# A change to a kernel

A Trainium2 kernel in raw Bass. Each change is traced through the code before it is run; then its result is given, and at the end why.

## The inputs

From the reference program:

~~~python
kernel_name = 'mk_sandwich_d1_jaxref_r4_b49a8e'
~~~

The reference program's inputs, by name, type and shape:

~~~text
L0_attn_input_tensor: float32 [8, 1024, 256]
L0_attn_Wx: float32 [512, 256]
L0_attn_Wz: float32 [512, 256]
L0_attn_conv_w: float32 [512, 1, 4]
L0_attn_conv_b: float32 [512]
L0_attn_Wb: float32 [512, 512]
L0_attn_Wc: float32 [512, 512]
L0_attn_Wdt: float32 [8, 512]
L0_attn_b_dt: float32 [8]
L0_attn_log_a: float32 [8]
L0_attn_d_param: float32 [8]
L0_attn_gn_w: float32 [512]
L0_attn_gn_b: float32 [512]
L0_attn_Wout: float32 [256, 512]
L0_ffn_w1: float32 [1024, 256]
L0_ffn_b1: float32 [1024]
L0_ffn_w2: float32 [256, 1024]
L0_ffn_b2: float32 [256]
~~~

## The kernel

This version passes the check below. Parts that the changes do not touch are left out, as marked.

~~~python
from contextlib import ExitStack
import concourse.bass as bass
from concourse import mybir
F32 = mybir.dt.float32
F16 = mybir.dt.float16
ALU = mybir.AluOpType
ACT = mybir.ActivationFunctionType
AX_X = mybir.AxisListType.X
AX_XY = mybir.AxisListType.XY
P = 128
NB, T, D = 8, 1024, 256
INNER, HEADS, HD, NS = 512, 8, 64, 64
# ... lines 13 to 15 left out
BLK = 512
NJ = T // BLK
NQ = BLK // P
KD = D // P
KI = INNER // P
HP = P // HD
# ... lines 22 to 30 left out
PARTS = P // (NQ * HEADS)
HALF = P // 2
# ... lines 33 to 44 left out
def latest(*counts):
    return [c for c in counts if not any(d[0] is c[0] and d.rest > c.rest for d in counts)]
class Signal:
    def __init__(self, sem, each, step=1):
        self.sem, self.each, self.step = sem, each, step
    def count(self, t, n):
        return Count(self.sem, t.b, self.each * self.step, ((t.d + 1) * self.each + n) * self.step)
    def prime(self, eng):
        eng.sem_inc(self.sem, self.each * self.step)
class Ring:
# ... lines 55 to 57 left out
        for n, key in enumerate(keys):
# ... lines 59 to 61 left out
        self.read = {}
    def bank(self, key):
        return self.tensors[self.place[key][0]]
    def full_sem(self, key):
        return self.full_sems[self.place[key][0]]
    def full(self, t, key):
        k, m = self.place[key]
        if self.freed is not None:
            return Count(self.full_sems[k], 0, 0, self.once[k] + m + 1)
        return Count(self.full_sems[k], t.b, self.each[k], self.once[k] + (t.d + 1) * self.each[k] + m + 1)
    def empty(self, t, key):
        k, m = self.place[key]
        if m == 0 and self.freed is not None:
            return self.freed[k]
        of = self.last_use(k) if m == 0 else [x for x in self.keys if self.place[x] == (k, m - 1)][0]
        signal, n = self.read[of]
        if t is None:
            return signal, n
        return signal.count(t.ago(1) if m == 0 else t, n)
# ... lines 81 to 136 left out
def mamba_sandwich_kernel(nc, x, Wx, Wz, conv_w, conv_b, Wb, Wc, Wdt, b_dt, log_a, d_param, gn_w, gn_b,
                          Wout, w1, b1, w2, b2, out):
    ctx = ExitStack()
    with ctx:
        def sb(name, shape, dt=F32):
            return ctx.enter_context(nc.sbuf_tensor(name, shape, dt))
        def sem(name):
            return ctx.enter_context(nc.semaphore(name))
        ident = sb("ident", [P, P])
        upto = sb("upto", [P, P])
        after = sb("after", [P, P])
        ident_h = sb("ident_h", [P, P], F16)
        past = sb("past", [P, P], F16)
        ones = sb("ones", [P, P])
        head_mean = sb("head_mean", [P, P])
# ... lines 152 to 157 stand in the diff
        WxT = [sb(f"WxT{i}", [P, KD, INNER], F16) for i in range(2)]
        WzT = [sb(f"WzT{i}", [P, KD, INNER], F16) for i in range(2)]
        WbT = [sb(f"WbT{i}", [P, KI, HEADS * NS], F16) for i in range(2)]
        WcT = [sb(f"WcT{i}", [P, KI, HEADS * NS], F16) for i in range(2)]
        WdtT = [sb(f"WdtT{i}", [P, KI, HEADS], F16) for i in range(2)]
# ... lines 163 to 187 left out
        yT = sb("yT", [P, KI, T])
# ... lines 189 to 198 left out
        da = da_wide[:, 0, :]
        decays = sb("decays", [P, NQ * (HEADS + KI)])
        to_end = decays[:, 0:NQ * HEADS].rearrange("p (q h) -> p q h", q=NQ)
        over_chunk = decays[:, NQ * HEADS:NQ * (HEADS + KI)].rearrange("p (q c) -> p q c", q=NQ)
        cum_hi = sb("cum_hi", [P, P], F16)
# ... lines 204 to 209 stand in the diff
        bt = [sb(f"bt{r}", [P, HEADS * NS]) for r in range(2)]
        Cd = [sb(f"Cd{r}", [P, KI, P]) for r in range(2)]
        state = sb("state", [P, KI, HD])
        LNS = ("in", "mid", "ff", "end")
# ... lines 214 to 234 left out
        Wb_in, Wc_in = zs[:, :, 0:INNER], zs[:, :, INNER:2 * INNER]
# ... lines 236 to 241 left out
        before = [("Wx", k) for k in range(KD)] + [("Wz", k) for k in range(KD)]
# ... lines 243 to 246 left out
        def uses(kind, *at):
            if kind in ("xT", "xi", "z", "B", "C", "dt", "cums", "sums", "Wo", "H", "O"):
                return [(kind, *at)]
            if kind == "front":
                return [*[("seg", *at, g) for g in range(HP)], ("X", *at), ("Bt", *at), ("E", *at)]
# ... lines 252 to 258 stand in the diff
        own_keys, tail_keys, in_keys = [], [], []
        for who, kind, *at in turn_steps(False, False):
            (tail_keys if who == "tail" else in_keys if kind in ("xT", "cums", "sums") else own_keys).extend(uses(kind, *at))
        in_keys.sort(key=lambda key: (key[1], ("xT", "cums", "sums").index(key[0]), key))
        last_keys = [key for _, kind, *at in last_tail() for key in uses(kind, *at)]
# ... lines 264 to 280 left out
        def full(t, key):
            return ring_of(t, key).full(t, key)
        def empty(t, key):
            return ring_of(t, key).empty(t, key)
        def bank(t, key):
            return ring_of(t, key).bank(key)
        def full_sem(t, key):
            return ring_of(t, key).full_sem(key)
        masks_zero = sem("masks_zero")
        masks_made = sem("masks_made")
        picks = sem("picks")
        ends_set = sem("ends_set")
        arrived = {w: sem(f"arrived_{w}") for w in ("Wx", "Wz", "Wb", "Wc", "Wdt", "Wout", "w1", "w2", "vectors")}
# ... lines 294 to 302 left out
        NCH = NJ * NQ
# ... lines 304 to 333 left out
        seg_exp = Signal(sem("seg_exp"), NCH * HP)
        mt_out = Signal(sem("mt_out"), NCH * HP)
        xdt_out = Signal(sem("xdt_out"), NCH)
        xdw_out = Signal(sem("xdw_out"), NCH)
        bt_out = Signal(sem("bt_out"), NCH)
        E_out = Signal(sem("E_out"), NCH)
        Cd_out = Signal(sem("Cd_out"), NCH)
        YI_done = Signal(sem("YI_done"), NCH)
# ... lines 342 to 348 stand in the diff
        gn_rs = Signal(sem("gn_rs"), 1)
        yn_out = Signal(sem("yn_out"), NJ * 2 * KI)
        g_out = Signal(sem("g_out"), KI)
        g_late = Signal(sem("g_late"), (2 * NJ - 1) * KI)
# ... lines 353 to 366 left out
        x_v = x.rearrange("b (j q p) d -> b j p q d", j=NJ, p=P)
        out_v = out.rearrange("b (j q p) d -> b j p q d", j=NJ, p=P)
        VECTORS = 8 + HP
        MASKS_ZERO, MASKS_MADE = 8, HP + 4
# ... lines 371 to 376 stand in the diff
            return ap.rearrange("p (h n) -> p h n", h=HEADS)
        def before_block(t, j):
            return (t.ago(1), NJ - 1) if j == 0 else (t, j - 1)
        def two_before(t, n):
            m = (n - 2) % NCH
# ... lines 382 to 385 left out
        read = {("gn",): (gn_step, 3)}
        for j in range(NJ):
# ... lines 388 to 390 left out
            for c in range(KI):
                for name, signal in (("xi", tap_out), ("z", z_read), ("B", B_out), ("C", C_out)):
                    read[(name, j, c)] = signal, j * KI + c + 1
            read[("dt", j)] = dt_step, j * DT + 1
            read[("cums", j)] = cum_split, j + 1
# ... lines 396 to 407 stand in the diff
                read[("Wo", j, m)] = mid_out, j * NQ + 2 * m + 2
                read[("O", j, m)] = y2_scaled, j * NQ // 2 + m + 1
        for r in (*rings, final):
            r.read = read
        last_uses = [(read[r.last_use(k)], Batch(batches[id(r)], -1)) for r in rings for k in range(len(r.tensors))]
# ... lines 413 to 421 left out
            run(turn_steps(False, True), NB - 1, handlers)
            run(last_tail(), NB, handlers)
        block = ctx.enter_context(nc.Block())
        @block.sync
# ... lines 426 to 431 stand in the diff
            def rows(view, t, j):
                return view[bass.ds(t.number(), 1), j].rearrange("a p q d -> p (a q) d")
            def load_x(t, j):
                sp.wait_ge(*xn_made.count(t.ago(1), (j + 1) * NQ))
                sp.dma_start(xt[j][:, :, :], rows(x_v, t, j)).then_inc(x_in[j].sem, 16)
            def load_u(t, j):
                sp.wait_ge(*stored[j].count(t.ago(1), 1))
                sp.dma_start(u[j][:, :, :], rows(x_v, t, j)).then_inc(u_in[j].sem, 16)
            def store(t, j):
                sp.wait_ge(*o_out.count(t, (j + 1) * NQ))
                sp.dma_start(rows(out_v, t, j), u[j][:, :, :]).then_inc(stored[j].sem, 16)
            load_x(Batch(0), 0)
# ... lines 444 to 451 stand in the diff
                load("w1", w1_in, w1.rearrange("(m p) d -> p m d", p=P))
                load("vectors", taps[:, :, :], conv_w.rearrange("(c p) o k -> p c (o k)", p=P))
                load("vectors", conv_bias[:, :], conv_b.rearrange("(c p) -> p c", p=P))
                load("vectors", gnw[:, :], gn_w.rearrange("(c p) -> p c", p=P))
# ... lines 456 to 483 left out
        def _(pool):
# ... lines 485 to 489 left out
            for g in range(HP):
                pool.memset(head_mean[g * HD:(g + 1) * HD, g * HD:(g + 1) * HD], 1.0 / HD).then_inc(masks_made, 1)
# ... lines 492 to 512 left out
            def add_input(t, j):
                pool.wait_ge(*u_in[j].count(t, 1))
                for i in range(NQ):
                    pool.wait_ge(*mid_out.count(t, j * NQ + i + 1))
                    pool.tensor_tensor(u[j][:, i, :], u[j][:, i, :], un[:, i, :], ALU.add).then_inc(u_out.sem, 1)
            def add_bias(t, j, m):
# ... lines 519 to 521 left out
                pool.tensor_tensor(v, v, b2_row[:, None, :].to_broadcast([P, 2, D]), ALU.add).then_inc(y2_out.sem, 1)
# ... lines 523 to 527 left out
            def gate(t, j, m):
                n = 2 * j + m
                for c in range(KI if n else 0):
                    at = slice(n * BLK // 2, (n + 1) * BLK // 2)
                    pool.wait_ge(*yn_out.count(t, n * KI + c + 1))
                    pool.tensor_tensor(yT[:, c, at], yT[:, c, at], zs[:, c, at], ALU.mult).then_inc(g_late.sem, 1)
            def front(t, j, q):
                n = ch(j, q)
                if n == 0:
                    pool.wait_ge(*YI_done.count(t.ago(1), NCH))
                    pool.wait_ge(*st_out.count(t.ago(1), NCH))
                    pool.sem_inc(state_seen, 1)
                    pool.memset(state[:, :, :], 0.0).then_inc(st_zero.sem, 1)
                pool.wait_ge(*xdt_out.count(t, n + 1))
                if q == 0:
                    pool.wait_ge(*decays_out.count(t, j + 1))
                s, sj, sq = two_before(t, n)
                pool.wait_ge(*full(s, ("St", sj, sq)))
                pool.tensor_tensor(xdw[n % 2][:, :, :], xdt[n % 2][:, :, :], per_head(to_end[:, q, :]), ALU.mult)\
                    .then_inc(xdw_out.sem, 1)
                pool.wait_ge(*E_out.count(t, n + 1))
                pool.wait_ge(*C_out.count(t, (j + 1) * KI))
                pool.tensor_tensor(Cd[n % 2][:, :, :], Cd[n % 2][:, :, :], CT[:, :, q * P:(q + 1) * P], ALU.mult)\
                    .then_inc(Cd_out.sem, 1)
            def carry(t, j, q):
                n = ch(j, q)
                pool.wait_ge(*YI_done.count(t, n + 1))
                if n == 0:
                    pool.wait_ge(*st_zero.count(t, 1))
                else:
                    pool.wait_ge(*st_out.count(t, n))
                pool.tensor_tensor(state[:, :, :], state[:, :, :],
                                   over_chunk[:, q, :, None].to_broadcast([P, KI, HD]), ALU.mult).then_inc(st_scaled.sem, 1)
            handlers = {
                "in_stat": inverse_root("in"), "mid_stat": inverse_root("mid"), "ff_stat": inverse_root("ff"),
                "end_root": inverse_root("end"), "gn_root": head_root, "mid_norm": add_input,
# ... lines 564 to 570 stand in the diff
            pool.wait_ge(ends_set, 2)
            pool.tensor_scalar(of_target[HALF:P, :, :], pair_mask[HALF:P, :, :], -1.0, None, ALU.mult)\
                .then_inc(ends_set, 1)
            pool.wait_ge(ends_set, 3)
# ... lines 575 to 580 stand in the diff
        def _(act):
            for s in (xh_hi, halo, xi_out, tap_out, xs_out, z_read, zs_out, sh_hi, C_out, dt_act, cum_high, decays_out,
                      skip_out, seg_exp, bt_out, E_out, yn_out, uh_hi, hf_out):
                s.prime(act)
            def high_half(dst, key):
                act.wait_ge(*setup.full(None, key))
                nc.scalar.activation(dst, setup.bank(key)[:, :], ACT.Copy, scale=SW).then_inc(w_split, 1)
# ... lines 588 to 595 left out
            act.wait_ge(*setup.full(None, ("Wdt", 0)))
            nc.scalar.activation(WdtT[0][:, :, :], setup.bank(("Wdt", 0))[:, 0:KI * HEADS].rearrange("p (k h) -> p k h", k=KI),
                                 ACT.Copy, scale=SW).then_inc(w_split, 1)
            for k in range(KI // 2):
                act.wait_ge(*setup.full(None, ("Wout", k)))
                nc.scalar.activation(WoutT[:, 2 * k:2 * k + 2, :], setup.bank(("Wout", k))[:, :].rearrange("p (k n) -> p k n", k=2),
                                     ACT.Copy).then_inc(act_set, 1)
            for f in range(KF // 2):
                act.wait_ge(*setup.full(None, ("w2", f)))
                nc.scalar.activation(sign2T[:, 2 * f:2 * f + 2, :], setup.bank(("w2", f))[:, :].rearrange("p (k n) -> p k n", k=2),
                                     ACT.Sign).then_inc(act_set, 1)
            for k in range(KD):
                for m in range(2):
                    act.wait_ge(*setup.full(None, ("w1", k, m)))
                    nc.scalar.activation(sign1T[:, k, m * 512:(m + 1) * 512], setup.bank(("w1", k, m))[:, :],
                                         ACT.Sign).then_inc(act_set, 1)
            act.wait_ge(arrived["vectors"], 16 * VECTORS)
# ... lines 613 to 617 left out
            def input_high(t, j, k):
                s, sj = before_block(t, j)
                act.wait_ge(*full(t, ("xT", j, k)))
                act.wait_ge(*full(s, ("z", sj, KI - 1)))
                nc.scalar.activation(xh[0][:, k, :], bank(t, ("xT", j, k))[:, :], ACT.Copy).then_inc(xh_hi.sem, 1)
            def project_x(t, j, c):
# ... lines 624 to 630 left out
                act.wait_ge(*full(t, ("xi", j, c)))
# ... lines 632 to 660 left out
            def x_high(t, j, c):
                act.wait_ge(*xs_out.count(t, j * KI + c + 1))
                if c == 0:
                    s, sj = before_block(t, j)
                    act.wait_ge(*full(s, ("C", sj, KI - 1)))
# ... lines 666 to 672 left out
            def skip_term(t, j):
                act.wait_ge(*xs_out.count(t, (j + 1) * KI))
                act.wait_ge(*full(t.ago(1), ("Wo", j, NQ // 2 - 1)))
# ... lines 676 to 678 left out
            def project_c(t, j, c):
                s, sj = before_block(t, j)
                for need in latest(full(t, ("C", j, c)), full(s, ("S", sj, NQ - 1, HP - 1))):
                    act.wait_ge(*need)
                if c == 0:
                    act.wait_ge(*Cd_out.count(s, (sj + 1) * NQ))
                nc.scalar.activation(CT[:, c, :], bank(t, ("C", j, c))[:, :], ACT.Copy, scale=1.0 / (SW * SX))\
                    .then_inc(C_out.sem, 1)
            def cum_top(t, j):
                s, sj = before_block(t, j)
                act.wait_ge(*full(t, ("cums", j)))
                act.wait_ge(*cum_split.count(s, sj + 1))
                nc.scalar.activation(cum_hi[:, :], bank(t, ("cums", j))[:, 0:P], ACT.Copy).then_inc(cum_high.sem, 1)
            def decay_exp(t, j):
                act.wait_ge(*full(t, ("sums", j)))
                s, sj = before_block(t, j)
                act.wait_ge(*st_scaled.count(s, (sj + 1) * NQ))
                act.wait_ge(*xdw_out.count(s, (sj + 1) * NQ))
                nc.scalar.activation(decays[:, :], bank(t, ("sums", j))[:, 0:NQ * (HEADS + KI)], ACT.Exp)\
                    .then_inc(decays_out.sem, 1)
            def front(t, j, q):
# ... lines 700 to 706 stand in the diff
                act.wait_ge(*full(t, ("Bt", j, q)))
                nc.scalar.activation(bt[n % 2][:, :], bank(t, ("Bt", j, q))[:, :], ACT.Copy).then_inc(bt_out.sem, 1)
                act.wait_ge(*full(t, ("E", j, q)))
                act.wait_ge(*YI_done.count(s, ch(sj, sq) + 1))
                nc.scalar.activation(Cd[n % 2][:, :, :].rearrange("p c t -> p (c t)"), bank(t, ("E", j, q))[:, :],
                                     ACT.Exp).then_inc(E_out.sem, 1)
# ... lines 713 to 719 left out
            def middle_high(t, j):
                s, sj = before_block(t, j)
                for k in range(KD):
                    for need in latest(full(t, ("uT", j, k)), full(s, ("H", sj, KF - 1))):
                        act.wait_ge(*need)
                    nc.scalar.activation(uh[0][:, k, :], bank(t, ("uT", j, k))[:, :], ACT.Copy).then_inc(uh_hi.sem, 1)
            def hidden(t, j, f):
                act.wait_ge(*full(t, ("H", j, f)))
# ... lines 728 to 736 left out
        def _(dve):
# ... lines 738 to 792 left out
            def step_mid(t, j):
                s = j * DT
                dve.wait_ge(*dt_act.count(t, j * 2 + 1))
                nc.vector.tensor_scalar(one_e[:, :, :], exp_v[:, :, :], 1.0, None, ALU.add).then_inc(dt_step.sem, 1)
# ... lines 797 to 801 left out
            def step_out(t, j):
                s = j * DT
                dve.wait_ge(*dt_act.count(t, j * 2 + 2))
                nc.vector.scalar_tensor_tensor(out=dt_raw[:, :, :], in0=v_dt[:, :, :], scalar=0.0, in1=log_u[:, :, :],
                                               op0=ALU.max, op1=ALU.add).then_inc(dt_step.sem, 1)
                dve.wait_ge(*dt_step.count(t, s + 6))
                nc.vector.tensor_tensor(dt_t[:, :, :], dt_raw[:, :, :], e_rest[:, :, :], ALU.add).then_inc(dt_step.sem, 1)
# ... lines 809 to 813 left out
                dve.wait_ge(*full(p, ("sums", pj)))
# ... lines 815 to 817 left out
            def project_b(t, j, c):
                s, sj = before_block(t, j)
                for need in latest(full(t, ("B", j, c)), full(s, ("S", sj, NQ - 1, HP - 1))):
                    dve.wait_ge(*need)
# ... lines 822 to 825 left out
            def decay_ends(t, j):
# ... lines 827 to 832 left out
                dve.wait_ge(*full(s, ("E", sj, NQ - 1)))
                nc.vector.tensor_tensor(of_target[0:HALF, :, :], cum[0:HALF, None, :].to_broadcast([HALF, KI, P]),
                                        pair_mask[0:HALF, :, :], ALU.mult).then_inc(ends_made.sem, 1)
                nc.vector.tensor_tensor(
                    of_source[HALF:P, :, :, :].rearrange("p q g s -> p (q g) s"),
                    cum[HALF:P, None, :].to_broadcast([HALF, NQ * HP, P]),
                    chunk_mask[HALF:P, :, :, :].rearrange("p q g s -> p (q g) s"), ALU.mult).then_inc(ends_made.sem, 1)
            def front(t, j, q):
# ... lines 841 to 847 stand in the diff
                                        ALU.mult).then_inc(xdt_out.sem, 1)
            def score(t, j, q):
                n = ch(j, q)
                for g in range(HP):
                    dve.wait_ge(*full(t, ("S", j, q, g)))
                    dve.wait_ge(*seg_exp.count(t, n * HP + g + 1))
                    v = mt[n % 2][:, g].rearrange("p c t -> p (c t)")
                    nc.vector.tensor_tensor(v, bank(t, ("S", j, q, g))[:, :], v, ALU.mult).then_inc(mt_out.sem, 1)
            def carry(t, j, q):
                n = ch(j, q)
                dve.wait_ge(*full(t, ("St", j, q)))
                dve.wait_ge(*st_scaled.count(t, n + 1))
                nc.vector.tensor_tensor(state[:, :, :], state[:, :, :],
                                        bank(t, ("St", j, q))[:, 0:KI * HD].rearrange("p (c n) -> p c n", c=KI),
# ... lines 862 to 875 stand in the diff
            def head_moments(t):
                dve.wait_ge(*gn_st.count(t, NJ * 2 * KI))
                dve.sem_inc(stats_seen, 1)
                for c in range(KI):
# ... lines 880 to 884 left out
                nc.vector.tensor_tensor(gn_mom[:, :, 1], gn_mom[:, :, 1], gn_sq[:, :], ALU.add).then_inc(gn_step.sem, 1)
            def head_variance(t):
                dve.wait_ge(*full(t, ("gn",)))
# ... lines 888 to 893 left out
                nc.vector.scalar_tensor_tensor(out=gn_var[:, :], in0=gn_head[:, :, 1], scalar=EPS, in1=gn_msq[:, :],
                                               op0=ALU.add, op1=ALU.subtract).then_inc(gn_step.sem, 1)
# ... lines 896 to 902 left out
            def gate(t, j, m):
                for c in range(0 if j or m else KI):
                    at = slice(0, BLK // 2)
                    dve.wait_ge(*yn_out.count(t, c + 1))
                    nc.vector.tensor_tensor(yT[:, c, at], yT[:, c, at], zs[:, c, at], ALU.mult).then_inc(g_out.sem, 1)
            def attention_tile(t, j, i):
                return bank(t, ("Wo", j, i // 2))[:, (i % 2) * D:(i % 2 + 1) * D]
            def middle_stats(t, j):
                statistics("mid", t, j, lambda i: attention_tile(t, j, i),
                           lambda i: dve.wait_ge(*full(t, ("Wo", j, i // 2))))
            def middle_norm(t, j):
                s, sj = before_block(t, j)
                dve.wait_ge(*full(s, ("uT", sj, KD - 1)))
# ... lines 916 to 928 left out
            def hidden_split(t, j, f):
                n = j * KF + f
                dve.wait_ge(*hf_out.count(t, n + 1))
                if f == 0:
                    s, sj = before_block(t, j)
                    dve.wait_ge(*full(s, ("O", sj, NQ // 2 - 1)))
# ... lines 935 to 938 left out
            def ffn_out(t, j, m):
# ... lines 940 to 942 left out
                dve.wait_ge(*full(t, ("O", j, m)))
# ... lines 944 to 954 left out
            handlers = {
# ... lines 956 to 958 left out
                "carry": carry, "back": back, "head_stat": head_stats, "gn_sum": head_moments, "gn_root": head_variance,
                "gn_fold": head_fold, "gate": gate, "mid_stat": middle_stats, "mid_norm": middle_norm,
                "ff_stat": ff_stats, "ff_norm": ff_norm, "uT": middle_low, "H": hidden_split, "O": ffn_out,
                "end_stat": end_stats, "end_norm": end_norm}
            dve.wait_ge(masks_made, MASKS_MADE)
            nc.vector.tensor_reduce(of_pair[:, :], ident[:, :].rearrange("p (a c g) -> p c a g", c=KI, g=HP), AX_XY,
                                    ALU.add).then_inc(picks, 1)
            for q in range(NQ):
# ... lines 967 to 972 stand in the diff
            halves = {"Wx": WxT, "Wz": WzT, "Wb": WbT, "Wc": WcT}
            for n, key in enumerate(lows[:-1]):
                w, k = halves[key[0]], key[1]
# ... lines 976 to 983 left out
            dve.wait_ge(arrived["w2"], 16)
            nc.vector.tensor_reduce(alpha2[:, :], w2_in, AX_X, ALU.add, apply_absolute_value=True).then_inc(dve_set, 1)
# ... lines 986 to 990 left out
            dve.wait_ge(arrived["vectors"], 16 * VECTORS)
            nc.vector.tensor_scalar(last_tap[:, :], taps[:, :, TAPS - 1], 1.0 / SW, None, ALU.mult).then_inc(dve_set, 1)
            dve.wait_ge(*setup.full(None, ("alpha2", 0)))
# ... lines 994 to 996 left out
            dve.wait_ge(arrived["w1"], 16)
            nc.vector.tensor_reduce(alpha1[:, :], w1_in, AX_X, ALU.add, apply_absolute_value=True).then_inc(dve_set, 1)
            dve.wait_ge(dve_set, 4)
            nc.vector.tensor_scalar(alpha1[:, :], alpha1[:, :], 1.0 / D, None, ALU.mult).then_inc(dve_set, 1)
# ... lines 1001 to 1007 stand in the diff
            pe.wait_ge(masks_made, MASKS_MADE)
            pe.wait_ge(masks_zero, MASKS_ZERO)
            rings[2].prime(pe)
            def turn_weights(key, parts, id_=None):
                if setup.place[key][1]:
                    pe.wait_ge(*setup.empty(None, key))
                for n, part in enumerate(parts):
                    rows, w = part.shape[0], setup.bank(key)
                    mm = nc.tensor.transpose(w[:, n * rows:(n + 1) * rows], part, ident[0:rows, 0:rows])
                mm.then_inc(setup.full_sem(key), 1)
            def cols(k):
                return slice(k * P, (k + 1) * P)
            for name, w in (("Wx", Wx_in), ("Wz", Wz_in)):
                pe.wait_ge(arrived[name], 16)
# ... lines 1022 to 1028 stand in the diff
            turn_weights(("Wdt", 0), [Wdt_in[:, cols(k)] for k in range(KI)])
            pe.wait_ge(arrived["Wout"], 16)
            for k in range(KI // 2):
                turn_weights(("Wout", k), [Wout_in[:, m, cols(2 * k + kk)] for kk in range(2) for m in range(KD)])
            pe.wait_ge(arrived["w2"], 16)
            for f in range(KF // 2):
                turn_weights(("w2", f), [w2_in[:, m, cols(2 * f + ff)] for ff in range(2) for m in range(KD)])
            pe.wait_ge(arrived["w1"], 16)
# ... lines 1037 to 1040 left out
            pe.wait_ge(*setup.empty(None, ("alpha2", 0)))
            for k in range(KD):
                mm = nc.tensor.matmul(setup.bank(("alpha2", 0))[:, cols(k)], alpha2_wide[k], ident[:, :],
                                      start=True, stop=True)
            mm.then_inc(setup.full_sem(("alpha2", 0)), 1)
# ... lines 1046 to 1051 left out
            def split_product(t, key, w, v, n, m, ready=None):
                pe.wait_ge(*empty(t, key))
                terms = [(k, i, h) for k in range(n) for i, h in ((0, 0), (1, 0), (0, 1))]
                for a, (k, i, h) in enumerate(terms):
                    if ready and i == h == 0:
                        pe.wait_ge(*ready(k))
                    mm = nc.tensor.matmul(bank(t, key)[:, :], w[i][:, k, cols(m)], v[h][:, k, :], start=(a == 0),
                                          stop=(a == len(terms) - 1))
                mm.then_inc(full_sem(t, key), 1)
            def turn_tokens(t, name, j, k, src, made):
                key = (name, j, k)
                pe.wait_ge(*empty(t, key))
                for i in range(NQ):
                    if k == 0:
                        pe.wait_ge(*made.count(t, j * NQ + i + 1))
                    mm = nc.tensor.transpose(bank(t, key)[:, cols(i)], src[:, i, cols(k)], ident[:, :])
                mm.then_inc(full_sem(t, key), 1)
# ... lines 1069 to 1076 left out
            def step_size(t, j):
                key = ("dt", j)
                for need in latest(empty(t, key), sh_lo.count(t, (j + 1) * KI)):
                    pe.wait_ge(*need)
                terms = [(k, i, h) for k in range(KI) for i, h in ((0, 0), (1, 0), (0, 1))]
                for q in range(NQ):
                    for a, (k, i, h) in enumerate(terms):
                        mm = nc.tensor.matmul(bank(t, key)[:, q * HEADS:(q + 1) * HEADS], sh[h][:, k, cols(q)],
                                              WdtT[i][:, k, :], start=(a == 0), stop=(a == len(terms) - 1))
                mm.then_inc(full_sem(t, key), 1)
# ... lines 1087 to 1091 left out
            def running_sums(t, j):
                key = ("cums", j)
                pe.wait_ge(*dt_step.count(t, (j + 1) * DT))
                pe.wait_ge(*empty(t, key))
                nc.tensor.matmul(bank(t, key)[:, 0:P], da_wide[:, :, :].rearrange("p a n -> p (a n)"), upto[:, :],
                                 start=True, stop=True).then_inc(full_sem(t, key), 1)
            def decay_sums(t, j):
                key = ("sums", j)
                pe.wait_ge(*empty(t, key))
# ... lines 1101 to 1107 stand in the diff
                if q == 0:
                    pe.wait_ge(*ends_made.count(t, (j + 1) * 2))
                for g in range(HP):
                    key = ("seg", j, q, g)
                    pe.wait_ge(*empty(t, key))
                    nc.tensor.matmul(bank(t, key)[:, :], ident_h[:, :], past[:, None, :].to_broadcast([P, KI, P]),
                                     start=True, stop=False)
                    nc.tensor.matmul(bank(t, key)[:, :], of_source[:, q, g, :],
                                     of_target[:, :, :].rearrange("p c t -> p (c t)"), start=False, stop=True)\
                        .then_inc(full_sem(t, key), 1)
                for name, src in (("X", xs), ("Bt", BT)):
                    key = (name, j, q)
                    for need in latest(empty(t, key), B_out.count(t, (j + 1) * KI), C_out.count(t, (j + 1) * KI)):
                        pe.wait_ge(*need)
                    for c in range(KI):
                        mm = nc.tensor.transpose(bank(t, key)[:, cols(c)], src[:, c, cols(q)], ident[:, :])
# ... lines 1124 to 1130 stand in the diff
                for g in range(HP):
                    pe.wait_ge(*empty(t, ("S", j, q, g)))
# ... lines 1133 to 1139 stand in the diff
                            mm.then_inc(full_sem(t, key), 1)
# ... lines 1141 to 1170 stand in the diff
                nc.tensor.matmul(bank(t, ("gn",))[:, 0:2 * KI], head_mean[:, :],
                                 gn_mom[:, :, :].rearrange("p c s -> p (c s)"), start=True, stop=True)\
                    .then_inc(full_sem(t, ("gn",)), 1)
            def attention_out(t, j, m):
# ... lines 1175 to 1177 left out
                pe.wait_ge(*empty(t, key))
                for i in (2 * m, 2 * m + 1):
                    for c in range(KI):
                        mm = nc.tensor.matmul(bank(t, key)[:, (i % 2) * D:(i % 2 + 1) * D],
                                              yT[:, c, (j * NQ + i) * P:(j * NQ + i + 1) * P], WoutT[:, c, :],
                                              start=(c == 0), stop=(c == KI - 1))
                mm.then_inc(full_sem(t, key), 1)
# ... lines 1185 to 1187 left out
            def hidden(t, j, f):
                key = ("H", j, f)
                for need in latest(empty(t, key), uh_lo.count(t, (j + 1) * KD)):
                    pe.wait_ge(*need)
                terms = [(k, i) for k in range(KD) for i in range(2)]
                for a, (k, i) in enumerate(terms):
                    mm = nc.tensor.matmul(bank(t, key)[:, :], sign1T[:, k, cols(f)], uh[i][:, k, :],
                                          start=(a == 0), stop=(a == len(terms) - 1))
                mm.then_inc(full_sem(t, key), 1)
            def ffn_out(t, j, m):
                key = ("O", j, m)
                pe.wait_ge(*empty(t, key))
                for i in (2 * m, 2 * m + 1):
                    terms = [(f, p) for f in range(KF) for p in range(2)]
                    for a, (f, p) in enumerate(terms):
                        if i == p == 0:
                            pe.wait_ge(*hh_lo.count(t, j * KF + f + 1))
                        mm = nc.tensor.matmul(bank(t, key)[:, (i % 2) * D:(i % 2 + 1) * D], hh[p][:, f, cols(i)],
                                              sign2T[:, f, :], start=(a == 0), stop=(a == len(terms) - 1))
                mm.then_inc(full_sem(t, key), 1)
# ... lines 1208 to 1229 left out
~~~

## The check

Each version is built for the chip and then run in the instruction-level simulator with its race detector on. The run must end, and the outputs must be finite and agree with the reference within bounds. A version can fail by a data race, a semaphore race, a deadlock, NaN or inf, wrong values, a read of memory that it has not written, or a refusal by the build. The simulator fills memory that was never written with NaN and refuses most reads of bytes that still belong to an earlier tile.

## Change 1, to the kernel above

~~~diff
--- before.py
+++ after.py
@@ -152,6 +152,8 @@
         power = sb("power", [P, 4])
         of_pair = sb("of_pair", [P, KI])
         of_chunk = sb("of_chunk", [P, NQ, HP])
+        of_head = sb("of_head", [P, NQ * HEADS])
+        of_half = sb("of_half", [P, HP, NQ])
         minus_low = sb("minus_low", [P, 1])
         pair_mask = sb("pair_mask", [P, KI, P], F16)
         chunk_mask = sb("chunk_mask", [P, NQ, HP, P], F16)
@@ -204,6 +206,7 @@
         cum = sb("cum", [P, P], F16)
         of_source = sb("of_source", [P, NQ, HP, P], F16)
         of_target = sb("of_target", [P, KI, P], F16)
+        of_end = sb("of_end", [P, NQ, HP, HD], F16)
         mt = [sb(f"mt{r}", [P, HP, KI, P]) for r in range(2)]
         xdt = [sb(f"xdt{r}", [P, HEADS, HD]) for r in range(2)]
         xdw = [sb(f"xdw{r}", [P, HEADS, HD]) for r in range(2)]
@@ -252,7 +255,7 @@
             if kind == "score":
                 return [("S", *at, g) for g in range(HP)]
             if kind == "carry":
-                return [("St", *at), ("Y", *at)]
+                return [("St", *at), *[("Y", *at, p) for p in range(HP)]]
             if kind == "uT":
                 return [("uT", *at, k) for k in range(KD)]
             return [("gn",)] if kind == "gn_mean" else []
@@ -342,7 +345,7 @@
         st_zero = Signal(sem("st_zero"), 1)
         st_scaled = Signal(sem("st_scaled"), NCH)
         st_out = Signal(sem("st_out"), NCH)
-        yT_out = Signal(sem("yT_out"), NCH)
+        yT_out = Signal(sem("yT_out"), NCH * HP)
         gn_st = Signal(sem("gn_st"), NJ * 2 * KI)
         gn_mo = Signal(sem("gn_mo"), KI)
         gn_step = Signal(sem("gn_step"), 8)
@@ -371,6 +374,11 @@
         DVE_SETUP, ACT_SETUP = 5, KI // 2 + 2 * KD + KF // 2
         def ch(j, q):
             return j * NQ + q
+        def half(h):
+            return slice((h + h // HP) % HP * NS, ((h + h // HP) % HP + 1) * NS)
+        def of_half_tile(ap, g):
+            return ap.rearrange("p (q a f) -> p q a f", q=NQ, f=2 * HP)[..., 0:4:3] if g == 0 else \
+                ap.rearrange("p (q a f) -> p q a f", q=NQ, f=2 * HP)[..., 1:3]
         def per_head(ap):
             return ap[:, :, None].to_broadcast([P, HEADS, HD])
         def heads(ap):
@@ -396,12 +404,13 @@
             read[("sums", j)] = decays_out, j + 1
             for q in range(NQ):
                 n = ch(j, q)
-                for name, signal in (("X", xdt_out), ("Bt", bt_out), ("E", E_out), ("Y", yT_out)):
+                for name, signal in (("X", xdt_out), ("Bt", bt_out), ("E", E_out)):
                     read[(name, j, q)] = signal, n + 1
                 read[("St", j, q)] = st_out, n + 1
                 for g in range(HP):
                     read[("seg", j, q, g)] = seg_exp, n * HP + g + 1
                     read[("S", j, q, g)] = mt_out, n * HP + g + 1
+                    read[("Y", j, q, g)] = yT_out, n * HP + g + 1
             for f in range(KF):
                 read[("H", j, f)] = hf_out, j * KF + f + 1
             for m in range(NQ // 2):
@@ -426,6 +435,10 @@
         def _(sp):
             def load(name, dst, src):
                 sp.dma_start(dst, src).then_inc(arrived[name], 16)
+            def load_turned(name, dst, src):
+                load(name, dst[:, 0::2, :], src[:, 0::2, :])
+                for g in range(HP):
+                    load(name, dst[g * NS:(g + 1) * NS, 1::2, :], src[(1 - g) * NS:(2 - g) * NS, 1::2, :])
             for j in range(NJ):
                 for signal in (x_in[j], u_in[j], stored[j]):
                     signal.prime(sp)
@@ -444,8 +457,8 @@
             with nc.allow_non_contiguous_dma(reason="vectors, once"):
                 load("Wx", Wx_in, Wx.rearrange("(m p) d -> p m d", p=P))
                 load("Wz", Wz_in, Wz.rearrange("(m p) d -> p m d", p=P))
-                load("Wb", Wb_in, Wb.rearrange("(m p) d -> p m d", p=P))
-                load("Wc", Wc_in, Wc.rearrange("(m p) d -> p m d", p=P))
+                load_turned("Wb", Wb_in, Wb.rearrange("(m p) d -> p m d", p=P))
+                load_turned("Wc", Wc_in, Wc.rearrange("(m p) d -> p m d", p=P))
                 load("Wdt", Wdt_in, Wdt)
                 load("Wout", Wout_in, Wout.rearrange("(m p) d -> p m d", p=P))
                 load("w2", w2_in, w2.rearrange("(m p) d -> p m d", p=P))
@@ -564,7 +577,7 @@
                 "O": add_bias, "end_add": add_middle,
                 "gate": gate, "front": front, "carry": carry}
             run(first_norm(), 0, handlers)
-            pool.wait_ge(picks, 2 + NQ)
+            pool.wait_ge(picks, 3 + NQ + HP)
             pool.tensor_copy(pair_mask[:, :, :], of_pair[:, :, None].to_broadcast([P, KI, P])).then_inc(ends_set, 1)
             pool.tensor_copy(chunk_mask[:, :, :, :], of_chunk[:, :, :, None].to_broadcast([P, NQ, HP, P]))\
                 .then_inc(ends_set, 1)
@@ -575,6 +588,9 @@
             pool.tensor_copy(of_source[0:HALF, :, :, :], chunk_mask[0:HALF, :, :, :]).then_inc(ends_set, 1)
             pool.wait_ge(ends_set, 4)
             pool.tensor_copy(ident_h[:, :], ident[:, :]).then_inc(ends_set, 1)
+            pool.wait_ge(ends_set, 5)
+            pool.tensor_copy(of_end[:, :, :, :], of_half[:, :, :].rearrange("p g q -> p q g")[:, :, :, None]
+                             .to_broadcast([P, NQ, HP, HD])).then_inc(ends_set, 1)
             pool.wait_ge(arrived["vectors"], 16 * VECTORS)
             all_batches(pool, handlers)
         @block.scalar
@@ -700,7 +716,7 @@
                 n = ch(j, q)
                 s, sj, sq = two_before(t, n)
                 for g in range(HP):
-                    for need in latest(full(t, ("seg", j, q, g)), full(s, ("Y", sj, sq))):
+                    for need in latest(full(t, ("seg", j, q, g)), full(s, ("Y", sj, sq, HP - 1))):
                         act.wait_ge(*need)
                     nc.scalar.activation(mt[n % 2][:, g].rearrange("p c t -> p (c t)"),
                                          bank(t, ("seg", j, q, g))[:, :], ACT.Exp).then_inc(seg_exp.sem, 1)
@@ -841,7 +857,7 @@
                 n = ch(j, q)
                 r = n % 2
                 s, sj, sq = two_before(t, n)
-                for need in latest(full(t, ("X", j, q)), full(s, ("Y", sj, sq))):
+                for need in latest(full(t, ("X", j, q)), full(s, ("Y", sj, sq, HP - 1))):
                     dve.wait_ge(*need)
                 dve.wait_ge(*xdw_out.count(s, ch(sj, sq) + 1))
                 nc.vector.tensor_tensor(xdt[r][:, :, :], heads(bank(t, ("X", j, q))[:, :]), per_head(dt_t[:, q, :]),
@@ -862,14 +878,15 @@
                                         ALU.add).then_inc(st_out.sem, 1)
             def back(t, j, q):
                 n = ch(j, q)
-                dve.wait_ge(*full(t, ("Y", j, q)))
                 dve.wait_ge(*skip_out.count(t, (j + 1) * KI))
-                v = yT[:, :, n * P:(n + 1) * P]
-                nc.vector.tensor_tensor(v, bank(t, ("Y", j, q))[:, :].rearrange("p (c t) -> p c t", c=KI), v,
-                                        ALU.add).then_inc(yT_out.sem, 1)
-            def head_stats(t, j, half):
-                n = 2 * j + half
-                dve.wait_ge(*yT_out.count(t, (n + 1) * NQ // 2))
+                for p in range(HP):
+                    dve.wait_ge(*full(t, ("Y", j, q, p)))
+                    v = yT[:, p::2, n * P:(n + 1) * P]
+                    nc.vector.tensor_tensor(v, bank(t, ("Y", j, q, p))[:, 0:KI // HP * P].rearrange("p (c t) -> p c t", t=P),
+                                            v, ALU.add).then_inc(yT_out.sem, 1)
+            def head_stats(t, j, m):
+                n = 2 * j + m
+                dve.wait_ge(*yT_out.count(t, (n + 1) * NQ // 2 * HP))
                 for c in range(KI):
                     nc.vector.bn_stats(gn_stats[:, c, n, :], yT[:, c, n * BLK // 2:(n + 1) * BLK // 2])\
                         .then_inc(gn_st.sem, 1)
@@ -967,6 +984,11 @@
                 nc.vector.tensor_reduce(of_chunk[:, q, :],
                                         ident[:, :].rearrange("p (a q c g) -> p q g a c", q=NQ, c=KI, g=HP)[:, q], AX_XY,
                                         ALU.add).then_inc(picks, 1)
+            nc.vector.tensor_reduce(of_head[:, :], ident[:, :].rearrange("p (a n) -> p n a", a=PARTS), AX_X, ALU.add)\
+                .then_inc(picks, 1)
+            dve.wait_ge(picks, 2 + NQ)
+            for g in range(HP):
+                nc.vector.tensor_reduce(of_half[:, g, :], of_half_tile(of_head[:, :], g), AX_XY, ALU.add).then_inc(picks, 1)
             nc.vector.tensor_reduce(minus_low[:, :], ident[:, :].rearrange("p (a i n) -> p i a n", a=2, i=2)[:, 1], AX_XY,
                                     ALU.add, negate=True).then_inc(picks, 1)
             run(first_norm(), 0, handlers)
@@ -1001,7 +1023,7 @@
             dve.wait_ge(dve_set, DVE_SETUP)
             dve.wait_ge(alpha2_read, 1)
             dve.wait_ge(low_set, 2 * KD + 2 * KI + 1)
-            dve.wait_ge(ends_set, 5)
+            dve.wait_ge(ends_set, 6)
             all_batches(dve, handlers)
         @block.tensor
         def _(pe):
@@ -1022,7 +1044,7 @@
                 for k in range(KD):
                     turn_weights((name, k), [w[:, m, cols(k)] for m in range(KI)])
             for name, w in (("Wb", Wb_in), ("Wc", Wc_in)):
-                pe.wait_ge(arrived[name], 16)
+                pe.wait_ge(arrived[name], 16 * (1 + HP))
                 for k in range(KI):
                     turn_weights((name, k), [w[:, m, cols(k)] for m in range(KI)])
             pe.wait_ge(arrived["Wdt"], 16)
@@ -1101,7 +1123,7 @@
                 nc.tensor.matmul(bank(t, key)[:, 0:NQ * HEADS], after[:, :], da, start=True, stop=True)
                 for g in range(HP):
                     mm = nc.tensor.matmul(bank(t, key)[g * HD:(g + 1) * HD, NQ * HEADS:NQ * (HEADS + KI)], ones[:, 0:HD],
-                                          da.rearrange("p (q c g) -> p g (q c)", q=NQ, g=HP)[:, g, :], start=True, stop=True)
+                                          of_half_tile(da, g), start=True, stop=True)
                 mm.then_inc(full_sem(t, key), 1)
             def front(t, j, q):
                 n = ch(j, q)
@@ -1124,7 +1146,7 @@
                     mm.then_inc(full_sem(t, key), 1)
                 key = ("E", j, q)
                 pe.wait_ge(*empty(t, key))
-                nc.tensor.matmul(bank(t, key)[:, :], of_source[0:HALF, q].rearrange("p g s -> p (g s)")[:, HALF:HALF + P],
+                nc.tensor.matmul(bank(t, key)[:, :], of_end[0:HALF, q].rearrange("p g s -> p (g s)"),
                                  of_target[0:HALF, :, :].rearrange("p c t -> p (c t)"), start=True, stop=True)\
                     .then_inc(full_sem(t, key), 1)
             def score(t, j, q):
@@ -1133,7 +1155,7 @@
                 for c in range(KI):
                     for g in range(HP):
                         key = ("S", j, q, g)
-                        rows = slice(g * NS, (g + 1) * NS)
+                        rows = half(c * HP + g)
                         mm = nc.tensor.matmul(bank(t, key)[:, cols(c)], BT[rows, c, cols(q)], CT[rows, c, cols(q)],
                                               start=True, stop=True)
                         if c == KI - 1:
@@ -1141,30 +1163,34 @@
             def carry(t, j, q):
                 n = ch(j, q)
                 r = n % 2
-                st, y = ("St", j, q), ("Y", j, q)
-                for need in latest(empty(t, st), empty(t, y), bt_out.count(t, n + 1), xdw_out.count(t, n + 1),
-                                   Cd_out.count(t, n + 1), st_out.count(t, n) if n else st_zero.count(t, 1)):
+                st, y = ("St", j, q), [("Y", j, q, p) for p in range(HP)]
+                for need in latest(empty(t, st), bt_out.count(t, n + 1), xdw_out.count(t, n + 1)):
                     pe.wait_ge(*need)
                 for h in range(HEADS):
-                    c, rows = h // HP, slice(h % HP * NS, (h % HP + 1) * NS)
-                    mm = nc.tensor.matmul(bank(t, st)[rows, c * HD:(c + 1) * HD], bt[r][:, h * NS:(h + 1) * NS],
-                                          xdw[r][:, h, :], start=True, stop=True)
+                    c, rows = h // HP, half(h)
+                    mm = nc.tensor.matmul(bank(t, st)[rows, c * HD:(c + 1) * HD],
+                                          bt[r][:, c * P + rows.start:c * P + rows.stop], xdw[r][:, h, :],
+                                          start=True, stop=True)
                 mm.then_inc(full_sem(t, st), 1)
+                for need in latest(*[empty(t, key) for key in y], Cd_out.count(t, n + 1),
+                                   st_out.count(t, n) if n else st_zero.count(t, 1)):
+                    pe.wait_ge(*need)
                 for h in range(HEADS):
-                    c, rows = h // HP, slice(h % HP * NS, (h % HP + 1) * NS)
-                    mm = nc.tensor.matmul(bank(t, y)[rows, cols(c)], state[rows, c, :], Cd[r][rows, c, :],
-                                          start=(c == 0), stop=False)
+                    c, g, rows = h // HP, h % HP, half(h)
+                    mm = nc.tensor.matmul(bank(t, y[c % 2])[g * HD:(g + 1) * HD, cols(c // 2)], state[rows, c, :],
+                                          Cd[r][rows, c, :], start=(c < 2), stop=False)
                 mm.then_inc(YI_done.sem, 1)
             def back(t, j, q):
                 n = ch(j, q)
                 r = n % 2
-                key = ("Y", j, q)
                 pe.wait_ge(*mt_out.count(t, (n + 1) * HP))
-                for h in range(HEADS):
-                    c, g = h // HP, h % HP
-                    mm = nc.tensor.matmul(bank(t, key)[g * HD:(g + 1) * HD, cols(c)], xdt[r][:, h, :], mt[r][:, g, c, :],
-                                          start=False, stop=(h >= HEADS - HP))
-                mm.then_inc(full_sem(t, key), 1)
+                for p in range(HP):
+                    key = ("Y", j, q, p)
+                    for c in range(p, KI, 2):
+                        for g in range(HP):
+                            mm = nc.tensor.matmul(bank(t, key)[g * HD:(g + 1) * HD, cols(c // 2)], xdt[r][:, c * HP + g, :],
+                                                  mt[r][:, g, c, :], start=False, stop=(c >= KI - 2))
+                    mm.then_inc(full_sem(t, key), 1)
             def head_means(t):
                 pe.wait_ge(*gn_step.count(t, 2))
                 pe.wait_ge(*empty(t, ("gn",)))
~~~

### Trace

1. Hunks, in order.
 - New SBUF tensors: `of_head` [128,32] F32, `of_half` [128,2,4] F32, `of_end` [128,4,2,64] F16.
 - `uses("carry")` names St, Y0, Y1 instead of St, Y.
 - `yT_out` counts NCH*HP = 16 per batch.
 - Helpers `half(h)` and `of_half_tile`; read table with ("Y", j, q, g).
 - SP: `load_turned` for Wb and Wc, three DMAs each.
 - Pool: picks wait of 9, a sixth `ends_set` step that writes `of_end`.
 - ACT and DVE `front`: slot release by full of Y, HP-1.
 - DVE `back`: two adds; `head_stats`: new count.
 - DVE setup: `of_head`, `of_half`; `ends_set` wait of 6.
 - PE: arrived wait of 48; sums, E, score, St, YI and back matmuls.

2. Head placement. `half(h)` gives block (h + h//2) % 2. For h = 0..7 this is 0,1,1,0,0,1,1,0. The odd pairs c = 1, 3 are turned over. `load_turned` copies m = 0, 2 straight and, for m = 1, 3, fills dst 0:64 from src 64:128 and dst 64:128 from src 0:64. These agree. All 128 partitions and all four m are written, so the transposes read no unwritten byte.

3. Can the 48 be met before all the data is there? Three DMAs add 16 each and the wait is for 16*(1+HP) = 48, the full sum. The Trainium skill's DMA page warns of intermediate values when transfers share a semaphore; 48 needs every increment of all three. No printed line waits for a smaller value of Wb or Wc. Closed.

4. Picks. `of_pair` 1, `of_chunk` four times gives 5, `of_head` 6. DVE waits for 2+NQ = 6 before reading `of_head`, so the same-engine read after write is covered. `of_half` gives 7, 8 and `minus_low` 9. Pool waits for 3+4+2 = 9. The count matches.

5. Selector values. `of_head` has a = 4, n = 32: one where p % 32 == n. `of_half_tile` splits 32 into q=4, a=2, f=4. `0:4:3` takes f = 0, 3, heads 0,3,4,7, exactly the heads with half 0. `1:3` takes heads 1,2,5,6, half 1. Flattened (a, f) order is c = 0,1,2,3 in both cases. The reduction over XY leaves [128,4], the shape of `of_half[:, g, :]`.

6. Sums. The rhs `of_half_tile(da, g)` has 4*2*2 = 16 elements against 16 output columns, q outer and c inner, the order `over_chunk` views. Its 4-D shape against a 2-D output: the seg matmul already pairs a 3-D broadcast rhs with `bank[:, :]`, so element count is what must agree. `over_chunk` rows g now hold heads of half g, like the state rows.

7. `of_end`. Pool waits for picks 9 at the start of this setup, then for `ends_set` 5, and its copy makes 6. Sequence: 1, 2, 3, 4, 5 (`ident_h`), 6. DVE waits for 6 before `all_batches`; PE waits for `ends_made` at q == 0, an increment DVE issues only after that. So E reads written bytes. lhsT is [64,128], rhs [64,512], both F16. Row g*64+s of column block c sums partitions with half g and pair c, one head in each 32-row copy, the same two copies as the old product summed. Cd rows and CT rows agree.

8. Score. BT and CT both use `half(c*HP+g)`, so head c*2+g lands in bank S_g, cols(c), matching `mt[:, g, c]`. Question: do two row tiles meet in one bank? Order is (rows 0,S0),(64,S1),(64,S0),(0,S1),(0,S0). Bank S0 now takes rows 0 at c=0 and rows 64 at c=1; before, each bank had one row tile. The Trainium skill's PSUM page names concurrent writes of different row tiles to one bank × quadrant as a collision. Between the two S0 writes stands a matmul on the second's own row tile, started beside the first, with the same 128 columns. The second S0 write therefore begins only when that one has streamed, about when the first has too; the skill also says matmuls start and complete in program order. Exposure is narrow, yet no semaphore closes it. It stays as a doubt.

9. St. lhsT is `bt[:, c*128+rows.start : +64]`, the turned columns of transposed BT; output rows `half(h)`. For h=2: rows 64:128, bt columns 192:256, xdw head 2. Each matmul is its own start/stop group, with disjoint columns within each partition half, so cleared bits do no harm. Waits on bt, xdw and St's empty precede it.

10. YI. Waits for both Y empties, Cd and the state come before the first read of them. Bank y0: c=0 starts on partitions 0:64 (g=0) and 64:128 (g=1), separate quadrants; c=2 without start lands in cols(1) with clear bits and overwrites. Bank y1: c=1, then c=3, likewise. Row tiles: y0 partitions 0:64 always come from rows 0:64 and 64:128 from rows 64:128; y1 is crossed but constant. No bank × quadrant mixes row tiles here.

11. Back. p=0 handles c=0, 2 into cols 0, 1; p=1 handles c=1, 3. All accumulate on set bits; `stop` falls on c >= 2. Each p increments its own full once. DVE reads 256 columns as [128,2,128] against `yT[:, p::2, chunk]`, the same c pairs, and all 256 are written. One PSUM input per add is legal.

12. Counts. `yT_out` gets 2 per chunk; for n=0 `head_stats` needs 4 (chunks 0, 1), for n=3 it needs 16. `read[("Y",j,q,g)]` is n*2+g+1, last 16. Slot release: Y1 full at chunk n-2 comes after the last reads of `mt` and `xdt`, since PE matmuls complete in order and p=1 is last. bt reuse in ACT follows the same wait, and Cd still has `YI_done`.

13. Ring. Per chunk there is one key more. Key order St, Y0, Y1 matches the PE's writing order, and Y1 full does not depend on DVE reading Y0. `turn_steps` and the placement are left out; with two Y banks held from carry to back, a cycle cannot be excluded or shown. SBUF growth is 128+32+1024 = 1184 bytes per partition; the total cannot be formed.

14. Weighing. Layout, counts and accumulation bits agree throughout. The riskiest new access is YI on turned state rows, closed by `start=(c < 2)` with `y[c % 2]`. What remains is possible only: alternating row tiles in the S banks, and the unseen ring depth. The forecast is that the version passes.

Verdict before the run: it passes the check (chance of passing: 76 in 100).

### Result

The version failed with a data race.

~~~text
PsumBankConflict: PSUM bank conflict (core 0): PE WRITE(bank2) and the earlier PE WRITE(bank2) both use PSUM bank 2, partitions 0-31, and nothing orders them: the earlier instruction is PE instruction #312 and engine PE is only synchronized with PE instructions through #302. PSUM collision: two Tensor Engine matmuls from different row tiles (stationary operands at SBUF partitions 0 and 64, tiling mode 64x128) write the same PSUM bank quadrant (partitions 0-127 and 0-127) without ordering. The PE array runs different row tiles of one tiling mode concurrently; on trn2 this is NRT error 1004 (PSUM_COLLISION) at 4 or more fp32 columns per matmul and silently wrong sums at 1-2 columns.
Prior Instruction I-9682 :  PE Matmult wait:S[seg_exp]>=18 out=[dt.float32@bank2_set:[[512, 128], [1, 128]]] in=[dt.float32@CT_set:[[2048, 64], [1, 128]], dt.float32@BT_set:[[2048, 64], [1, 128]]] start_tensor_calc=True stop_tensor_calc=True tile_size=(64, 128) tile_position=(0, 0) 
Current Instruction I-9684 :  PE Matmult out=[dt.float32@bank2_set+128:[[512, 128], [1, 128]]] in=[dt.float32@CT_set+131584:[[2048, 64], [1, 128]], dt.float32@BT_set+131584:[[2048, 64], [1, 128]]] start_tensor_calc=True stop_tensor_calc=True tile_size=(64, 128) tile_position=(64, 0) 
~~~

## Trying a fix

Step 8 left this as a doubt: `rows = half(c * HP + g)` makes I-9682 (row tile 0, c=0) and I-9684 (row tile 64, c=1) share bank2. `score` must index banks by half; `chunk_mask` and `back`'s `mt` read must follow. YI banks keep fixed row tiles.

~~~diff
--- before.py
+++ after.py
@@ -580,5 +580,6 @@
             pool.wait_ge(picks, 3 + NQ + HP)
             pool.tensor_copy(pair_mask[:, :, :], of_pair[:, :, None].to_broadcast([P, KI, P])).then_inc(ends_set, 1)
-            pool.tensor_copy(chunk_mask[:, :, :, :], of_chunk[:, :, :, None].to_broadcast([P, NQ, HP, P]))\
+            pool.tensor_copy(chunk_mask[:, :, :, :], of_half[:, :, :].rearrange("p g q -> p q g")[:, :, :, None]
+                             .to_broadcast([P, NQ, HP, P]))\
                 .then_inc(ends_set, 1)
             pool.wait_ge(ends_set, 2)
@@ -1156,5 +1157,5 @@
                     for g in range(HP):
                         key = ("S", j, q, g)
-                        rows = half(c * HP + g)
+                        rows = slice(g * NS, (g + 1) * NS)
                         mm = nc.tensor.matmul(bank(t, key)[:, cols(c)], BT[rows, c, cols(q)], CT[rows, c, cols(q)],
                                               start=True, stop=True)
@@ -1190,5 +1191,5 @@
                         for g in range(HP):
                             mm = nc.tensor.matmul(bank(t, key)[g * HD:(g + 1) * HD, cols(c // 2)], xdt[r][:, c * HP + g, :],
-                                                  mt[r][:, g, c, :], start=False, stop=(c >= KI - 2))
+                                                  mt[r][:, (g + c) % HP, c, :], start=False, stop=(c >= KI - 2))
                     mm.then_inc(full_sem(t, key), 1)
             def head_means(t):
~~~

Bank S_g now takes only rows of half g, as before the change. `seg` g carries the decays of half g, so `mt[:, g, c]` holds head `c * HP + (g + c) % HP`, which `back` pairs with its `xdt`. Matmul order, counts and space stay the same; S_1 still finishes last. The remaining risks are the unseen ring with one more key per chunk and a left-out user of `chunk_mask`. Both look small. Chance of passing: 85 in 100.

The patched version passed the check.

The run confirms that tying each S bank to one row tile clears the conflict and that the two Y keys per chunk end without deadlock; the patched version was not run on a chip. The patch cures the fault, adds no wait and keeps the turned heads and the two Y banks; of the change it takes back only the `rows` line of `score`. The three hunks were tested only together. `of_chunk` and its four reductions remain, with no printed reader left. They could be removed only if no left-out line reads `of_chunk`, and the two waits on `picks` would have to be lowered by `NQ`.

## Why change 1 failed

The deciding rule is in the Trainium skill's PSUM page: different row tiles may not write one PSUM bank × quadrant at the same time, and software has to order them. Before the change, `rows = slice(g * NS, (g + 1) * NS)` tied the row tile to the bank through `g`, so no wait was needed.

A run on a chip could fail: the skill reports error 1004 for such pairs at 4 or more columns, and these write 128. This exact sequence, with one matmul between the pair, was not run on a chip.

The trace in hindsight. Step 8 found the exact pair and then talked it down: "The second S0 write therefore begins only when that one has streamed, about when the first has too". That assumed that queueing behind a neighbour on the same row tile orders the write against another row tile. The skill gives starts and ends in program order, which permits overlap, and says that a matmul's drain overlaps the next one's fill. The printed `score` loop has no wait between its matmuls.

Step 14 then ranked the unordered pair as "possible only" and named YI as the riskiest access, though step 10 had shown that each YI bank quadrant keeps one row tile. The pair stands in straight-line code with no wait in it, so it is unordered in every run, whether or not the two writes then overlap.

Step 13's ring doubt did not come true: the patched version keeps the two Y keys and its run ended. Its 1184 bytes hold.

To carry over. When a change moves a matmul's operands to other partitions while its output bank stays the same, list (row tile, bank, quadrant) in issue order. Writes from two different row tiles of one tiling mode into one bank × quadrant need a completion wait or an explicit drain between them, or separate banks as in the patch; an intervening matmul is neither.
